# Embedding lookup, pairwise bilinear feature interactions and a three-layer dense network

A Trainium2 kernel in raw Bass, and a series of changes to it. Each change is traced through the code, then its result is given.

The kernel looks up 39 embeddings for 512 samples: eight small tables through one-hot matmuls on the tensor engine, the other 31 through indirect DMAs issued by GpSimd. Each gathered feature is split into a high and a low part in `e_parts`, stacked through the PSUM tensor `spare` into `e_stack(f)`, and every four features are also transposed into `e_blk`. The 95 entries of `CHUNKS` multiply a stacked feature by pair weights into `t_ps`, the vector engine multiplies by `e_blk` into `prod`, and select matmuls sum the products into `z_ps` and then `z`. The first dense layer is built in twelve `layer1` steps that share `spare`, and closing loops finish the network. The sync, scalar, vector and tensor engines walk the one list `STEPS`, and counting semaphores such as `spare_filled`, `spare_out`, `prod_ready` and `summed` order them.

## The inputs

The reference program's inputs, by name, type and shape:

~~~text
dense_ctx: float32 [512, 16]
ids: int32 [512, 39]
tbl_0: float32 [125000, 32]
tbl_1: float32 [1000, 32]
tbl_2: float32 [1250, 32]
tbl_3: float32 [1000, 32]
tbl_4: float32 [1250, 32]
tbl_5: float32 [1250, 32]
tbl_6: float32 [12500, 32]
tbl_7: float32 [1250, 32]
tbl_8: float32 [1250, 32]
tbl_9: float32 [125000, 32]
tbl_10: float32 [1250, 32]
tbl_11: float32 [12500, 32]
tbl_12: float32 [1250, 32]
tbl_13: float32 [12500, 32]
tbl_14: float32 [12500, 32]
tbl_15: float32 [125000, 32]
tbl_16: float32 [1250, 32]
tbl_17: float32 [1000, 32]
tbl_18: float32 [125000, 32]
tbl_19: float32 [125000, 32]
tbl_20: float32 [1250, 32]
tbl_21: float32 [1250, 32]
tbl_22: float32 [12500, 32]
tbl_23: float32 [1250, 32]
tbl_24: float32 [1000, 32]
tbl_25: float32 [12500, 32]
tbl_26: float32 [1000, 32]
tbl_27: float32 [12500, 32]
tbl_28: float32 [1000, 32]
tbl_29: float32 [125000, 32]
tbl_30: float32 [1000, 32]
tbl_31: float32 [12500, 32]
tbl_32: float32 [1250, 32]
tbl_33: float32 [1250, 32]
tbl_34: float32 [1000, 32]
tbl_35: float32 [1250, 32]
tbl_36: float32 [12500, 32]
tbl_37: float32 [12500, 32]
tbl_38: float32 [1000, 32]
W_top1: float32 [757, 512]
b_top1: float32 [512]
W_top2: float32 [512, 256]
b_top2: float32 [256]
W_top3: float32 [256, 1]
L0_rec_w: float32 [32, 741, 32]
~~~

## The kernel

This version passes the check below.

~~~python
import concourse.bass as bass
from concourse import mybir
from contextlib import ExitStack
F = 39
D = 32
B = 512
P = 128
BT = B // P
Q = P // D
NBLK = (F + Q - 1) // Q
ROWS = [125000, 1000, 1250, 1000, 1250, 1250, 12500, 1250, 1250, 125000, 1250, 12500, 1250, 12500, 12500, 125000, 1250,
        1000, 125000, 125000, 1250, 1250, 12500, 1250, 1000, 12500, 1000, 12500, 1000, 125000, 1000, 12500, 1250, 1250,
        1000, 1250, 12500, 12500, 1000]
KH = 125
NHOT = 2
HOT = sorted(range(F), key=lambda f: ROWS[f])[:Q * NHOT]
ORDER = HOT + [f for f in range(F) if f not in HOT]
J = [max(ROWS[ORDER[Q * n + q]] for q in range(Q)) // KH for n in range(NHOT)]
JMAX = max(J)
NPAIR = F * (F - 1) // 2
DENSE = 16
H1, H2 = 512, 256
def pair_index(i, j):
    return i * F - i * (i + 1) // 2 + (j - i - 1)
def plan():
    chunks = []
    for f in range(F):
        n = f // Q
        cross = [(m, [(f, tuple(range(Q)))]) for m in range(n)]
        for m in range(0, n - 1, 2):
            chunks.append((f, cross[m:m + 2]))
        if n % 2:
            if f % 2:
                chunks.append((f, [(n - 1, [(f - 1, tuple(range(Q)))]), cross[n - 1]]))
            elif f == F - 1:
                chunks.append((f, [cross[n - 1], (n, [(Q * n + 1, (0,)), (Q * n + 2, (1,)), (Q * n, (2,))])]))
        if f % Q == Q - 1:
            a = Q * n
            chunks.append((f, [(n, [(a + 1, (0, 2, 3))]), (n, [(a + 2, (0,)), (a, (3,)), (a + 3, (2,))])]))
    return chunks
CHUNKS = plan()
TILES = [t for _, tiles in CHUNKS for t in tiles]
PARTS = [(m, f, qs) for m, parts in TILES for f, qs in parts]
NT, NW = len(TILES), len(PARTS)
FIRST_TILE = [sum(len(t) for _, t in CHUNKS[:k]) for k in range(len(CHUNKS) + 1)]
FIRST_PART = [sum(len(p) for _, t in CHUNKS[:k] for _, p in t) for k in range(len(CHUNKS) + 1)]
PIECE = 16
NPIECE = (NW + PIECE - 1) // PIECE
WC = PIECE * P // Q
ROWS_T = P // Q
KT = (NT + ROWS_T - 1) // ROWS_T
NBATCH = (NT + Q - 1) // Q
TBUF, WRING, EHL, NAT = 3, 3, 3, 3
PRODS = 5
FLUSH = (2, 4, 5)
def z_row(t, q):
    return t // ROWS_T, D * (t % Q) + Q * ((t % ROWS_T) // Q) + q
def batch_of(t):
    return t // Q
def last_chunk_of(batch):
    last = min(Q * batch + Q, NT) - 1
    return next(k for k in range(len(CHUNKS)) if FIRST_TILE[k + 1] > last)
def steps():
    out = [("table", 0)]
    piece = 0
    for n in range(NHOT):
        stacks = [("feature", Q * (n - 1) + q) for q in range(Q)] if n else []
        for j in range(J[n]):
            if stacks and j % 2 == 0:
                out.append(stacks.pop(0))
            out.append(("slice", n, j))
            if n + 1 < NHOT and j == 3:
                out.append(("table", n + 1))
            if j % W_SLICES == W_SLICES - 1:
                out.append(("weights", piece))
                piece += 1
        out += stacks + [("picked", n)]
    layer1 = [(done, (use, m)) for use, done in enumerate(FLUSH) for m in range(H1 // P)]
    next_layer1 = 0
    first_use = [next((k for k, c in enumerate(CHUNKS) if any(g == f for _, p in c[1] for g, _ in p)), len(CHUNKS))
                 for f in range(F)]
    need = [min(first_use[f:]) for f in range(F)]
    split, stack = Q * NHOT, Q * (NHOT - 1)
    def stacked():
        nonlocal stack
        out.append(("feature", stack))
        stack += 1
        if stack > Q * NHOT and (stack % Q == 0 or stack == F):
            out.append(("block", (stack - 1) // Q))
    for k in range(len(CHUNKS)):
        while split < F and need[split] <= k + AHEAD_SPLIT:
            if split - stack >= EHL - 1:
                stacked()
            else:
                out.append(("split", split))
                split += 1
        while stack < F and need[stack] <= k + AHEAD_STACK:
            stacked()
        if piece < NPIECE and k % W_CHUNKS == 0:
            out.append(("weights", piece))
            piece += 1
        out.append(("chunk", k))
        if layer1 and k >= max(last_chunk_of(layer1[0][0] * ROWS_T // Q - 1) + 5, next_layer1):
            out.append(("layer1", *layer1.pop(0)[1]))
            next_layer1 = k + LAYER1_GAP
    for _, unit in layer1:
        out.append(("layer1", *unit))
    return out
LAYER1_GAP = 3
W_SLICES = 4
TOP_AT = 30
W_CHUNKS = 2
WBUF = 2
AHEAD_SPLIT = 7
AHEAD_STACK = 3
STEPS = steps()
SPARE = [s for s in STEPS if s[0] in ("feature", "block", "layer1")]
USE = {s: n for n, s in enumerate(SPARE)}
def tower(nc, dense_t, ids_t, tables, hot_ids, hot_rows, pick_c, w_dense, w1_z, w1_dense, b1_t, w2_t, b2_t, w3_t, ident_c, select_c, out):
    fp32 = mybir.dt.float32
    fp32r = mybir.dt.float32r
    bf16 = mybir.dt.bfloat16
    fp16 = mybir.dt.float16
    int32 = mybir.dt.int32
    ALU = mybir.AluOpType
    ACT = mybir.ActivationFunctionType
    w_split = nc.dram_tensor("w_split", (NPIECE, 2, P, WC), fp32, kind="Internal").ap()
    ctx = ExitStack()
    with ctx:
        def sb(name, shape, dt=fp32):
            return ctx.enter_context(nc.sbuf_tensor(name, shape, dt))
        def sem(name):
            return ctx.enter_context(nc.semaphore(name))
        ids = sb("ids_sb", [P, (F - Q * NHOT) * BT], mybir.dt.int32)
        e_nat = sb("e_nat", [P, NAT, BT, Q, D])
        e_parts = sb("e_parts", [P, EHL, BT, 2, 2, D], fp32r)
        e_stack_hot = sb("e_stack_hot", [P, Q * NHOT, B], fp32r)
        e_blk = sb("e_blk", [P, NBLK, B])
        w_raw = sb("w_raw", [P, WBUF, WC])
        w_parts = sb("w_parts", [P, WBUF, 2, WC], fp32r)
        w_ring = sb("w_ring", [P, WRING, PIECE, P], fp32r)
        prod = sb("prod", [P, PRODS, 2, B])
        z = sb("z", [P, KT, B])
        w1 = sb("w1", [P, KT, H1])
        w1d = sb("w1d", [DENSE, H1])
        dense = sb("dense", [DENSE, B])
        w2 = sb("w2", [P, H1 // P, H2])
        w3 = sb("w3", [P, H2 // P])
        b1 = sb("b1", [P, H1 // P])
        b2 = sb("b2", [P, H2 // P])
        h1 = sb("h1", [P, H1 // P, B])
        h2 = prod[:, 0]
        y = prod[0:1, 1, 0, :]
        ident = sb("ident", [P, P])
        select = sb("select", [P, 2 * D - Q])
        ident_r = sb("ident_r", [P, P], fp32r)
        with ExitStack() as early:
            def early_sb(name, shape, dt):
                return early.enter_context(nc.sbuf_tensor(name, shape, dt))
            table = early_sb("table", [KH, NHOT, Q, JMAX, D], fp32)
            table_parts = early_sb("table_parts", [KH, 2, 3, Q, JMAX, D], bf16)
            hot_ids_16 = early_sb("hot_ids_16", [KH, 2, Q * B], fp16)
            row_of = early_sb("row_of", [KH, NHOT * JMAX], fp32)
            pick_in = early_sb("pick_in", [P, 2, P], fp32)
            pick = early_sb("pick", [P, 2, P], fp32r)
            e_high_t = early_sb("e_high_t", [P, B], fp32r)
            e_low_t = early_sb("e_low_t", [P, B], fp32r)
        e_stack_late = sb("e_stack_late", [P, F - Q * NHOT, B], fp32r)
        hot_ids_in = [a[0:KH, 0:Q, :].rearrange("p a b -> p (a b)").bitcast(int32) for a in (h1, w1)]
        onehot = z[0:KH].rearrange("p a b -> p (a b)").bitcast(bf16).rearrange("p (a b) -> p a b", a=KT // 2)
        def e_stack(f):
            return e_stack_hot[:, f, :] if f < Q * NHOT else e_stack_late[:, f - Q * NHOT, :]
        t_ps = [ctx.enter_context(nc.psum_tensor(f"t_ps{i}", [P, 2, B], fp32)) for i in range(TBUF)]
        z_ps = ctx.enter_context(nc.psum_tensor("z_ps", [P, B], fp32))
        spare = ctx.enter_context(nc.psum_tensor("spare", [P, B], fp32))
        h1_ps = [t_ps[m // 2][:, m % 2, :] for m in range(H1 // P)]
        h2_ps = [t_ps[2][:, m, :] for m in range(H2 // P)]
        y_ps = z_ps[0:1, :]
        ids_in = sem("ids_in")
        row_of_in = sem("row_of_in")
        consts_in = sem("consts_in")
        top_in = sem("top_in")
        table_in = [sem(f"table_in{n}") for n in range(NHOT)]
        hot_ids_arrived = [sem(f"hot_ids_arrived{n}") for n in range(2)]
        pick_ready = sem("pick_ready")
        table_high = sem("table_high")
        table_rest = sem("table_rest")
        table_mid = sem("table_mid")
        table_low = sem("table_low")
        hot_ids_ready = sem("hot_ids_ready")
        onehot_ready = sem("onehot_ready")
        onehot_used = sem("onehot_used")
        picked_out = sem("picked_out")
        hot_high = sem("hot_high")
        hot_low = sem("hot_low")
        gathered = [sem(f"gathered{f}") for f in range(F)]
        pad_zeroed = sem("pad_zeroed")
        e_high = sem("e_high")
        e_low = sem("e_low")
        spare_filled = sem("spare_filled")
        spare_out = sem("spare_out")
        w_raw_in = [sem(f"w_raw_in{i}") for i in range(WBUF)]
        w_high = sem("w_high")
        w_low = sem("w_low")
        w_saved = [sem(f"w_saved{i}") for i in range(WBUF)]
        w_loaded = [sem(f"w_loaded{i}") for i in range(WRING)]
        t_ready = sem("t_ready")
        prod_ready = sem("prod_ready")
        summed = sem("summed")
        z_out = sem("z_out")
        h1_sum = sem("h1_sum")
        h1_added = sem("h1_added")
        h1_ready = sem("h1_ready")
        h2_sum = sem("h2_sum")
        h2_ready = sem("h2_ready")
        y_sum = sem("y_sum")
        y_ready = sem("y_ready")
        y_stored = sem("y_stored")
        def rows_twice(f):
            rows = e_nat[:, f // Q % NAT, :, f % Q, :]
            return bass.AP(rows.tensor, rows.offset, [rows.ap[0], rows.ap[1], [0, 2], rows.ap[2]])
        block = ctx.enter_context(nc.Block())
        @block.gpsimd
        def _(pool):
            nc.gpsimd.memset(e_blk[P - D:P, NBLK - 1, :], 0.0).then_inc(pad_zeroed, 1)
            pool.wait_ge(ids_in, 16)
            def gather(f):
                if f % Q == 0 and f // Q >= NAT + NHOT:
                    pool.wait_ge(spare_filled, USE["block", f // Q - NAT] + 1)
                for bt in range(BT):
                    at = (f - Q * NHOT) * BT + bt
                    pool.indirect_dma_start(
                        out=e_nat[:, f // Q % NAT, bt, f % Q, :], out_offset=None, in_=tables[ORDER[f]],
                        in_offset=bass.IndirectOffsetOnAxis(ap=ids[:, at:at + 1], axis=0),
                    ).then_inc(gathered[f], 16)
            for f in range(Q * NHOT, F):
                gather(f)
        @block.sync
        def _(sp):
            def raw(i):
                sp.dma_start(w_raw[:, i % WBUF, :], w_dense[i]).then_inc(w_raw_in[i % WBUF], 16)
            def load(i):
                sp.wait_ge(w_saved[i % WBUF], 16 * (i // WBUF + 1))
                if i >= WRING:
                    last = PIECE * (i - WRING + 1)
                    sp.wait_ge(t_ready, next(k for k in range(len(CHUNKS)) if FIRST_PART[k + 1] >= last) + 1)
                for s in range(2):
                    piece = w_split[i, s]
                    twice = bass.AP(piece.tensor, piece.offset, [[0, 2], [Q * WC, D], [1, Q * WC]])
                    sp.dma_start(w_ring[2 * D * s:2 * D * (s + 1), i % WRING].bitcast(fp32).rearrange("p a b -> p (a b)"),
                                 twice).then_inc(w_loaded[i % WRING], 16)
            def hot(n):
                for q in range(Q):
                    rows = tables[ORDER[Q * n + q]].rearrange("(p j) x -> p j x", p=KH)
                    sp.dma_start(table[:, n, q, 0:rows.shape[1], :], rows).then_inc(table_in[n], 16)
                every = hot_ids[n]
                every = bass.AP(every.tensor, every.offset, [[0, KH], [1, Q * B]])
                sp.dma_start(hot_ids_in[n % 2], every).then_inc(hot_ids_arrived[n % 2], 16)
            sp.dma_start(ids[:], ids_t).then_inc(ids_in, 16)
            hot(0)
            sp.dma_start(row_of[:], hot_rows).then_inc(row_of_in, 16)
            hot(1)
            sp.dma_start(pick_in[:], pick_c).then_inc(consts_in, 16)
            raw(0)
            sp.dma_start(ident[:], ident_c).then_inc(consts_in, 16)
            sp.dma_start(select[:], select_c).then_inc(consts_in, 16)
            raw(1)
            loaded = 0
            for step in STEPS:
                if step[0] == "weights":
                    i = step[1]
                    sp.wait_ge(w_high, i + 1)
                    sp.wait_ge(w_low, i + 1)
                    sp.dma_start(w_split[i].rearrange("s p x -> p s x"),
                                 w_parts[:, i % WBUF].bitcast(fp32)).then_inc(w_saved[i % WBUF], 16)
                    if i + WBUF < NPIECE:
                        raw(i + WBUF)
                    if loaded < min(i, WRING):
                        load(loaded)
                        loaded += 1
                elif step[0] == "chunk":
                    if WRING <= loaded < NPIECE and FIRST_PART[step[1]] >= PIECE * (loaded - WRING + 1):
                        load(loaded)
                        loaded += 1
                    if step[1] == TOP_AT:
                        sp.wait_ge(hot_ids_ready, NHOT)
                        for tile, source in ((w1, w1_z), (w1d, w1_dense), (dense, dense_t), (w2, w2_t), (w3, w3_t),
                                             (b1, b1_t), (b2, b2_t)):
                            sp.dma_start(tile[:], source).then_inc(top_in, 16)
            sp.wait_ge(y_ready, 1)
            sp.dma_start(out.rearrange("b o -> o b"), y).then_inc(y_stored, 16)
            sp.wait_ge(y_stored, 16)
        @block.scalar
        def _(act):
            z_taken = 0
            top_waited = False
            def take_z():
                nonlocal z_taken
                last = min(ROWS_T // Q * (z_taken + 1), NBATCH)
                act.wait_ge(summed, last)
                nc.scalar.copy(z[:, z_taken, :], z_ps[:]).then_inc(z_out, 1)
                z_taken += 1
            for step in STEPS:
                if step[0] == "weights":
                    i = step[1]
                    act.wait_ge(w_raw_in[i % WBUF], 16 * (i // WBUF + 1))
                    if i >= WBUF:
                        act.wait_ge(w_saved[i % WBUF], 16 * (i // WBUF))
                    nc.scalar.copy(w_parts[:, i % WBUF, 0, :], w_raw[:, i % WBUF, :]).then_inc(w_high, 1)
                elif step[0] == "split":
                    f = step[1]
                    act.wait_ge(gathered[f], 16 * BT)
                    if f >= Q * NHOT + EHL:
                        act.wait_ge(spare_filled, USE["feature", f - EHL] + 1)
                    nc.scalar.copy(e_parts[:, f % EHL, :, :, 0, :], rows_twice(f)).then_inc(e_high, 1)
                elif step[0] == "feature":
                    f = step[1]
                    act.wait_ge(spare_filled, USE[step] + 1)
                    nc.scalar.copy(e_stack(f), spare[:]).then_inc(spare_out, 1)
                elif step[0] == "table":
                    n = step[1]
                    act.wait_ge(table_in[n], 16 * Q)
                    if n >= 2:
                        act.wait_ge(onehot_used, sum(J[:n - 1]))
                    part = [table_parts[:, n % 2, i, :, 0:J[n], :] for i in range(3)]
                    nc.scalar.copy(part[0], table[:, n, :, 0:J[n], :]).then_inc(table_high, 1)
                    act.wait_ge(table_rest, n + 1)
                    nc.scalar.copy(part[1], table[:, n, :, 0:J[n], :]).then_inc(table_mid, 1)
                elif step[0] == "picked":
                    n = step[1]
                    act.wait_ge(onehot_used, sum(J[:n + 1]))
                    nc.scalar.copy(e_blk[:, n, :], z_ps[:]).then_inc(picked_out, 1)
                    act.wait_ge(picked_out, n + 1)
                    if n:
                        act.wait_ge(spare_filled, USE["feature", Q * n - 1] + 1)
                    nc.scalar.copy(e_high_t[:], e_blk[:, n, :]).then_inc(hot_high, 1)
                elif step[0] == "block":
                    n = step[1]
                    rows = min(F - Q * n, Q) * D
                    act.wait_ge(spare_filled, USE[step] + 1)
                    nc.scalar.copy(e_blk[0:rows, n, :], spare[0:rows, :]).then_inc(spare_out, 1)
                elif step[0] == "layer1" and step[1] == 0:
                    m = step[2]
                    if not top_waited:
                        act.wait_ge(top_in, 16 * 7)
                        top_waited = True
                    act.wait_ge(spare_filled, USE[step] + 1)
                    nc.scalar.activation(h1[:, m, :], spare[:], ACT.Identity, bias=b1[:, m:m + 1]).then_inc(spare_out, 1)
                elif step[0] == "chunk":
                    if z_taken < KT - 1 and step[1] >= last_chunk_of(ROWS_T // Q * (z_taken + 1) - 1) + 3:
                        take_z()
            while z_taken < KT:
                take_z()
            for m in range(H1 // P):
                act.wait_ge(h1_added, m + 1)
                nc.scalar.activation(h1[:, m, :], h1[:, m, :], ACT.Relu).then_inc(h1_ready, 1)
            for m in range(H2 // P):
                act.wait_ge(h2_sum, m + 1)
                nc.scalar.activation(h2[:, m, :], h2_ps[m], ACT.Relu, bias=b2[:, m:m + 1]).then_inc(h2_ready, 1)
            act.wait_ge(y_sum, 1)
            nc.scalar.copy(y, y_ps).then_inc(y_ready, 1)
        @block.vector
        def _(dve):
            dve.wait_ge(pad_zeroed, 1)
            for step in STEPS:
                if step[0] == "table":
                    n = step[1]
                    dve.wait_ge(hot_ids_arrived[n % 2], 16 * (n // 2 + 1))
                    nc.vector.tensor_copy(hot_ids_16[:, n % 2, :], hot_ids_in[n % 2]).then_inc(hot_ids_ready, 1)
                    part = [table_parts[:, n % 2, i, :, 0:J[n], :] for i in range(3)]
                    rest = table[:, n, :, 0:J[n], :]
                    dve.wait_ge(table_high, n + 1)
                    nc.vector.tensor_tensor(rest, rest, part[0], ALU.subtract).then_inc(table_rest, 1)
                    dve.wait_ge(table_mid, n + 1)
                    nc.vector.tensor_tensor(part[2], rest, part[1], ALU.subtract).then_inc(table_low, 1)
                elif step[0] == "slice":
                    n, j = step[1:]
                    if (n, j) == (0, 0):
                        dve.wait_ge(row_of_in, 16)
                    dve.wait_ge(hot_ids_ready, n + 1)
                    at = sum(J[:n]) + j
                    if at >= KT // 2:
                        dve.wait_ge(onehot_used, at - KT // 2 + 1)
                    nc.vector.tensor_scalar(onehot[:, at % (KT // 2), :], hot_ids_16[:, n % 2, :],
                                            row_of[:, n * JMAX + j:n * JMAX + j + 1], None,
                                            ALU.is_equal).then_inc(onehot_ready, 1)
                elif step[0] == "picked":
                    n = step[1]
                    if n == 0:
                        dve.wait_ge(consts_in, 16 * 3)
                        nc.vector.tensor_copy(ident_r[:], ident[:])
                        nc.vector.tensor_copy(pick[:], pick_in[:]).then_inc(pick_ready, 1)
                    dve.wait_ge(hot_high, n + 1)
                    nc.vector.tensor_tensor(e_low_t[:], e_blk[:, n, :], e_high_t[:].bitcast(fp32),
                                            ALU.subtract).then_inc(hot_low, 1)
                elif step[0] == "weights":
                    i = step[1]
                    dve.wait_ge(w_high, i + 1)
                    nc.vector.tensor_tensor(w_parts[:, i % WBUF, 1, :], w_raw[:, i % WBUF, :],
                                            w_parts[:, i % WBUF, 0, :].bitcast(fp32), ALU.subtract).then_inc(w_low, 1)
                elif step[0] == "split":
                    f = step[1]
                    dve.wait_ge(e_high, f - Q * NHOT + 1)
                    nc.vector.tensor_tensor(e_parts[:, f % EHL, :, :, 1, :], rows_twice(f),
                                            e_parts[:, f % EHL, :, :, 0, :].bitcast(fp32), ALU.subtract).then_inc(e_low, 1)
                elif step[0] == "chunk":
                    k = step[1]
                    tiles = CHUNKS[k][1]
                    first, n = tiles[0][0], len(tiles)
                    by = e_blk[:, first:first + 2, :]
                    if tiles[-1][0] == first:
                        by = e_blk[:, first:first + 1, :].to_broadcast([P, n, B])
                    dve.wait_ge(t_ready, k + 1)
                    if tiles[-1][0] < NHOT:
                        dve.wait_ge(picked_out, tiles[-1][0] + 1)
                    else:
                        dve.wait_ge(spare_out, USE["block", tiles[-1][0]] + 1)
                    if k >= PRODS:
                        dve.wait_ge(summed, batch_of(FIRST_TILE[k - PRODS + 1] - 1) + 1)
                    nc.vector.tensor_tensor(prod[:, k % PRODS, 0:n, :], t_ps[k % TBUF][:, 0:n, :], by,
                                            ALU.mult).then_inc(prod_ready, 1)
                elif step[0] == "layer1" and step[1] > 0:
                    m = step[2]
                    dve.wait_ge(spare_filled, USE[step] + 1)
                    nc.vector.tensor_tensor(h1[:, m, :], spare[:], h1[:, m, :], ALU.add).then_inc(spare_out, 1)
            for m in range(H1 // P):
                dve.wait_ge(h1_sum, m + 1)
                nc.vector.tensor_tensor(h1[:, m, :], h1_ps[m], h1[:, m, :], ALU.add).then_inc(h1_added, 1)
        @block.tensor
        def _(pe):
            batches = 0
            def sums(upto):
                nonlocal batches
                while batches < NBATCH and last_chunk_of(batches) < upto:
                    b = batches
                    pe.wait_ge(prod_ready, last_chunk_of(b) + 1)
                    per = ROWS_T // Q
                    if b == 0:
                        pe.wait_ge(picked_out, NHOT)
                    elif b % per == 0:
                        pe.wait_ge(z_out, b // per)
                    for t in range(Q * b, min(Q * b + Q, NT)):
                        k = next(k for k in range(len(CHUNKS)) if FIRST_TILE[k + 1] > t)
                        g, at = t % Q, Q * (b % per)
                        last = nc.tensor.matmul(z_ps[D * g:D * (g + 1), :], select[:, D - Q - at:2 * D - Q - at],
                                                prod[:, k % PRODS, t - FIRST_TILE[k], :],
                                                start=(b % per == 0), stop=(b % per == per - 1 or t + Q >= NT))
                    last.then_inc(summed, 1)
                    batches += 1
            def spare_free(step):
                if USE[step]:
                    pe.wait_ge(spare_out, USE[step])
            stacks = 0
            top_waited = False
            for step in STEPS:
                if step[0] == "slice":
                    n, j = step[1:]
                    pe.wait_ge(table_low, n + 1)
                    if n and j == 0:
                        pe.wait_ge(picked_out, n)
                    at = sum(J[:n]) + j
                    pe.wait_ge(onehot_ready, at + 1)
                    for i in range(3):
                        for q in range(Q):
                            last = nc.tensor.matmul(z_ps[D * q:D * (q + 1), :], table_parts[:, n % 2, i, q, j, :],
                                                    onehot[:, at % (KT // 2), q * B:(q + 1) * B],
                                                    start=(j == 0 and i == 0), stop=(j == J[n] - 1 and i == 2))
                    last.then_inc(onehot_used, 1)
                elif step[0] == "feature" and step[1] < Q * NHOT:
                    f = step[1]
                    if f == 0:
                        pe.wait_ge(pick_ready, 1)
                    pe.wait_ge(hot_low, f // Q + 1)
                    spare_free(step)
                    rows = slice(D * (f % Q), D * (f % Q + 1))
                    nc.tensor.matmul(spare[:], pick[rows, 0, :], e_high_t[rows, :], start=True, stop=False)
                    nc.tensor.matmul(spare[:], pick[rows, 1, :], e_low_t[rows, :], start=False,
                                     stop=True).then_inc(spare_filled, 1)
                elif step[0] == "feature":
                    f = step[1]
                    pe.wait_ge(e_low, f - Q * NHOT + 1)
                    spare_free(step)
                    for bt in range(BT):
                        parts = e_parts[:, f % EHL, bt].rearrange("p r s x -> p (r s x)")
                        last = nc.tensor.matmul(spare[:, bt * P:(bt + 1) * P], parts, ident_r[:], start=True, stop=True)
                    last.then_inc(spare_filled, 1)
                elif step[0] == "block":
                    n = step[1]
                    fs = min(F - Q * n, Q)
                    spare_free(step)
                    for bt in range(BT):
                        last = nc.tensor.transpose(spare[0:fs * D, bt * P:(bt + 1) * P],
                                                   e_nat[:, n % NAT, bt, 0:fs, :].rearrange("p f x -> p (f x)"), ident[:])
                    last.then_inc(spare_filled, 1)
                elif step[0] == "layer1":
                    use, m = step[1:]
                    cols = slice(m * P, (m + 1) * P)
                    if not top_waited:
                        pe.wait_ge(top_in, 16 * 7)
                        top_waited = True
                    spare_free(step)
                    pe.wait_ge(z_out, FLUSH[use])
                    kts = range(FLUSH[use - 1] if use else 0, FLUSH[use])
                    if use == 0:
                        nc.tensor.matmul(spare[:], w1d[:, cols], dense[:], start=True, stop=False)
                    for kt in kts:
                        last = nc.tensor.matmul(spare[:], w1[:, kt, cols], z[:, kt, :],
                                                start=(use > 0 and kt == kts[0]), stop=(kt == kts[-1]))
                    last.then_inc(spare_filled, 1)
                elif step[0] == "chunk":
                    k = step[1]
                    sums(k - TBUF + 1)
                    if k >= TBUF:
                        pe.wait_ge(prod_ready, k - TBUF + 1)
                    part = FIRST_PART[k]
                    for n, (m, parts) in enumerate(CHUNKS[k][1]):
                        for at, (f, qs) in enumerate(parts):
                            i = part // PIECE
                            if part % PIECE == 0:
                                pe.wait_ge(w_loaded[i % WRING], 32 * (i // WRING + 1))
                            if USE["feature", f] + 1 > stacks:
                                stacks = USE["feature", f] + 1
                                pe.wait_ge(spare_out, stacks)
                            last = nc.tensor.matmul(t_ps[k % TBUF][:, n, :], w_ring[:, i % WRING, part % PIECE, :],
                                                    e_stack(f), start=(at == 0), stop=(at == len(parts) - 1))
                            part += 1
                    last.then_inc(t_ready, 1)
            sums(len(CHUNKS))
            pe.wait_ge(z_out, KT)
            for m in range(H1 // P):
                for kt in range(FLUSH[-1], KT):
                    last = nc.tensor.matmul(h1_ps[m], w1[:, kt, m * P:(m + 1) * P], z[:, kt, :],
                                            start=(kt == FLUSH[-1]), stop=(kt == KT - 1))
                last.then_inc(h1_sum, 1)
            for kt in range(H1 // P):
                pe.wait_ge(h1_ready, kt + 1)
                for m in range(H2 // P):
                    last = nc.tensor.matmul(h2_ps[m], w2[:, kt, m * P:(m + 1) * P], h1[:, kt, :],
                                            start=(kt == 0), stop=(kt == H1 // P - 1))
                    if kt == H1 // P - 1:
                        last.then_inc(h2_sum, 1)
            for m in range(H2 // P):
                pe.wait_ge(h2_ready, m + 1)
                last = nc.tensor.matmul(y_ps, w3[:, m:m + 1], h2[:, m, :], start=(m == 0), stop=(m == H2 // P - 1))
            last.then_inc(y_sum, 1)
def lay_out(inputs):
    import numpy as np
    def array(name):
        return np.ascontiguousarray(inputs[name])
    arrays = {f"tbl_{f}": array(f"tbl_{f}") for f in range(F)}
    ids = array("ids")[:, ORDER]
    arrays["hot_ids"] = np.ascontiguousarray(ids.T[:Q * NHOT].reshape(NHOT, Q * B))
    arrays["ids"] = np.ascontiguousarray(ids.reshape(BT, P, F).transpose(1, 2, 0)[:, Q * NHOT:].reshape(P, -1))
    arrays["dense"] = np.ascontiguousarray(array("dense_ctx").T)
    w = array("L0_rec_w")
    parts = np.zeros((D, NPIECE * PIECE, Q, D), w.dtype)
    for n, (m, f, qs) in enumerate(PARTS):
        for q in qs:
            a, b = ORDER[f], ORDER[Q * m + q]
            parts[:, n, q, :] = w[:, pair_index(b, a), :] if b < a else w[:, pair_index(a, b), :].T
    arrays["w"] = np.ascontiguousarray(parts.reshape(D, NPIECE, Q * WC).transpose(1, 0, 2).reshape(NPIECE, P, WC))
    w1 = array("W_top1")
    w1_z = np.zeros((P, KT, H1), w1.dtype)
    for t, (m, parts_) in enumerate(TILES):
        kt = z_row(t, 0)[0]
        for f, qs in parts_:
            for q in qs:
                a, b = ORDER[f], ORDER[Q * m + q]
                w1_z[z_row(t, q)[1], kt] = w1[pair_index(min(a, b), max(a, b))]
    arrays["w1_z"] = w1_z
    arrays["w1_dense"] = np.ascontiguousarray(w1[NPAIR:])
    arrays["b1"] = np.ascontiguousarray(array("b_top1").reshape(H1 // P, P).T)
    arrays["w2"] = np.ascontiguousarray(array("W_top2").reshape(H1 // P, P, H2).transpose(1, 0, 2))
    arrays["b2"] = np.ascontiguousarray(array("b_top2").reshape(H2 // P, P).T)
    arrays["w3"] = np.ascontiguousarray(array("W_top3").reshape(H2 // P, P).T)
    arrays["ident"] = np.eye(P, dtype=np.float32)
    select = np.zeros((P, 2 * D - Q), np.float32)
    for q in range(Q):
        select[D * q:D * (q + 1), D - Q + q] = 1.0
    arrays["select"] = select
    row_of = np.zeros((KH, NHOT, JMAX), np.float32)
    for n in range(NHOT):
        row_of[:, n, :J[n]] = np.arange(KH * J[n]).reshape(KH, J[n])
    arrays["hot_rows"] = row_of.reshape(KH, NHOT * JMAX)
    pick = np.zeros((Q, D, 2, 2, 2, D), np.float32)
    for s in range(2):
        for x in range(D):
            pick[:, x, s, :, s, x] = 1.0
    arrays["pick"] = pick.reshape(P, 2, P)
    return arrays
def kernel(**inputs):
    import concourse.bacc as _bacc
    from concourse import mybir as _mybir
    from concourse.bass_utils import run_bass_kernel_spmd as _run
    nc = _bacc.Bacc("TRN2", target_bir_lowering=False, num_devices=1)
    arrays = {f"in_{name}": a for name, a in lay_out(inputs).items()}
    aps = {name: nc.dram_tensor(name, a.shape, _mybir.dt.from_np(a.dtype), kind="ExternalInput").ap()
           for name, a in arrays.items()}
    out = nc.dram_tensor("out_y", (B, 1), _mybir.dt.float32, kind="ExternalOutput").ap()
    tower(nc, aps["in_dense"], aps["in_ids"], [aps[f"in_tbl_{f}"] for f in range(F)],
          aps["in_hot_ids"], aps["in_hot_rows"], aps["in_pick"], aps["in_w"], aps["in_w1_z"],
          aps["in_w1_dense"], aps["in_b1"], aps["in_w2"], aps["in_b2"], aps["in_w3"], aps["in_ident"],
          aps["in_select"], out)
    r = _run(nc, [arrays], core_ids=[0])
    return r.results[0]["out_y"]
~~~

## The check

Each version is built for the chip and then run in the instruction-level simulator with its race detector on. The run must end, and the outputs must be finite and agree with the reference within bounds. A version can fail by a data race (a PSUM bank conflict among them), a semaphore race, a deadlock, NaN or inf, wrong values, a read of memory that it has not written, or a refusal by the build. The simulator fills memory that was never written with NaN and refuses most reads of bytes that still belong to an earlier tile.

## Change 1, to the kernel above

~~~diff
--- before.py
+++ after.py
@@ -106,13 +106,13 @@
     for _, unit in layer1:
         out.append(("layer1", *unit))
     return out
-LAYER1_GAP = 3
+LAYER1_GAP = 4
 W_SLICES = 4
 TOP_AT = 30
 W_CHUNKS = 2
 WBUF = 2
-AHEAD_SPLIT = 7
-AHEAD_STACK = 3
+AHEAD_SPLIT = 5
+AHEAD_STACK = 2
 STEPS = steps()
 SPARE = [s for s in STEPS if s[0] in ("feature", "block", "layer1")]
 USE = {s: n for n, s in enumerate(SPARE)}
~~~

The change raises LAYER1_GAP from 3 to 4 and lowers AHEAD_SPLIT from 7 to 5 and AHEAD_STACK from 3 to 2, which moves steps within STEPS. Two things are to be checked: whether every `split` can get its `gathered[f]` from blocks placed earlier in STEPS, and whether the last `layer1` add into `h1` is ordered by a semaphore before the closing vector loop reads it.

Before `split` f is appended, the guard `if split - stack >= EHL - 1:` has called `stacked()` until `stack` is at least f - 1, whatever `AHEAD_SPLIT` is. The gather of f = 20 waits for block 2, which is emitted when `stack` reaches 12, and at `split` 20 `stack` is at least 19. The margin is the same at 24, 28, 32 and 36, so each `gathered[f]` can arrive.

`CHUNKS` has 95 entries. The units of use 2 start at chunk 84, and a gap of 4 puts three behind 84, 88 and 92. The fourth would need k = 96, so the final loop appends `("layer1", 2, 3)` behind chunk 94.

Its add writes `h1[:, 3, :]` one vector instruction after the last product. Ahead of `h1_sum`, PE waits for `spare_out` 58 and `prod_ready` 95, and both counts end at or before that product. The closing add for m = 3 waits for `h1_sum` 4 and reads the slice unordered: a data race. The Trainium skill's page "VectorE: DVE Perf Modes" says one intervening instruction removes such a stale read; three intervene, but the detector still asks for a semaphore.

Verdict: it fails with a data race.

Result: the version failed with a data race.

~~~text
RaceCondition: Single-core race (core 0)
READ(h1) without proper synchronization with prior op WRITE(h1) which is DVE instruction #174, but this READ is only synchronized with DVE instructions through #173.
Prior Instruction I-1394 : DVE TensorTensor wait:S[spare_filled]>=59 out=[dt.float32@h1_set+1536:[[2048, 128], [1, 512]]] in=[dt.float32@spare_set:[[512, 128], [1, 512]], dt.float32@h1_set+1536:[[2048, 128], [1, 512]]] op=AluOpType.add  update:S[spare_out]++1
Current Instruction I-1402 : DVE TensorTensor wait:S[h1_sum]>=4 out=[dt.float32@h1_set+1536:[[2048, 128], [1, 512]]] in=[dt.float32@t_ps1_set+512:[[1024, 128], [1, 512]], dt.float32@h1_set+1536:[[2048, 128], [1, 512]]] op=AluOpType.add  update:S[h1_added]++1
~~~

## Change 2, to the kernel above

~~~diff
--- before.py
+++ after.py
@@ -106,13 +106,13 @@
     for _, unit in layer1:
         out.append(("layer1", *unit))
     return out
-LAYER1_GAP = 3
+LAYER1_GAP = 2
 W_SLICES = 4
 TOP_AT = 30
 W_CHUNKS = 2
 WBUF = 2
-AHEAD_SPLIT = 7
-AHEAD_STACK = 3
+AHEAD_SPLIT = 5
+AHEAD_STACK = 2
 STEPS = steps()
 SPARE = [s for s in STEPS if s[0] in ("feature", "block", "layer1")]
 USE = {s: n for n, s in enumerate(SPARE)}
~~~

The change lowers LAYER1_GAP from 3 to 2, AHEAD_SPLIT from 7 to 5 and AHEAD_STACK from 3 to 2, so the steps interleave differently. Two things are to be checked: whether each vector add into `h1` is ordered by a semaphore before the next access to that slice, and whether every `feature` and `block` step still precedes the chunks that read `e_stack(f)` and `e_blk`.

With a gap of 2, the units of use 1 follow chunks 68, 70, 72 and 74, and those of use 2 follow 84, 86, 88 and 90. A use-1 add increments `spare_out`. The use-2 fill for the same m runs behind `pe.wait_ge(spare_out, USE[step])`, and its add waits for that fill through `spare_filled`. Behind the add at chunk 90 the strict-FIFO vector queue still carries the products of chunks 91 to 94. PE waits for `prod_ready` 95 in `sums(len(CHUNKS))` before it raises `h1_sum`, so each closing add is ordered, and `h1_added` orders the ReLU after it.

`need` is a suffix minimum of `first_use`, so it never falls. Before chunk k, `while stack < F and need[stack] <= k + AHEAD_STACK:` has stacked every feature first used by chunk k. `stacked()` emits block n directly behind feature 4n + 3, or behind 38 for block 9. The first reader of block n is the chunk that pairs its features among themselves, which also needs that feature stacked. Blocks 0 and 1 come from the `picked` steps, ahead of chunk 0. Both operands precede their chunks.

Verdict: it passes the check.

Result: the version passed the check.

## Change 3, on top of change 2

~~~diff
--- before.py
+++ after.py
@@ -106,9 +106,9 @@
     for _, unit in layer1:
         out.append(("layer1", *unit))
     return out
-LAYER1_GAP = 2
+LAYER1_GAP = 3
 W_SLICES = 4
-TOP_AT = 30
+TOP_AT = 12
 W_CHUNKS = 2
 WBUF = 2
 AHEAD_SPLIT = 5
@@ -136,8 +136,6 @@
         e_parts = sb("e_parts", [P, EHL, BT, 2, 2, D], fp32r)
         e_stack_hot = sb("e_stack_hot", [P, Q * NHOT, B], fp32r)
         e_blk = sb("e_blk", [P, NBLK, B])
-        w_raw = sb("w_raw", [P, WBUF, WC])
-        w_parts = sb("w_parts", [P, WBUF, 2, WC], fp32r)
         w_ring = sb("w_ring", [P, WRING, PIECE, P], fp32r)
         prod = sb("prod", [P, PRODS, 2, B])
         z = sb("z", [P, KT, B])
@@ -157,6 +155,8 @@
         with ExitStack() as early:
             def early_sb(name, shape, dt):
                 return early.enter_context(nc.sbuf_tensor(name, shape, dt))
+            w_raw = early_sb("w_raw", [P, WBUF, WC], fp32)
+            w_parts = early_sb("w_parts", [P, WBUF, 2, WC], fp32r)
             table = early_sb("table", [KH, NHOT, Q, JMAX, D], fp32)
             table_parts = early_sb("table_parts", [KH, 2, 3, Q, JMAX, D], bf16)
             hot_ids_16 = early_sb("hot_ids_16", [KH, 2, Q * B], fp16)
~~~

The change sets LAYER1_GAP to 3 and TOP_AT to 12, and allocates `w_raw` and `w_parts` inside the `early` scope. Two things are to be checked: whether the earlier load of `w1` comes after the last read of `hot_ids_in`, and whether every use of `w_raw` and `w_parts` is over before `e_stack_late` is written at the bytes that scope gives back.

`hot_ids_in[1]` is `w1[0:KH, 0:Q, :]` under another type, and its reader is the `tensor_copy` that increments `hot_ids_ready`. There are two such copies, one per table step. At chunk 12 the sync engine executes `sp.wait_ge(hot_ids_ready, NHOT)`, a wait for 2, ahead of the DMA into `w1`. The earlier load is ordered.

`w_raw` is the first tensor of `early`, so its slot 0, 2048 bytes per partition, lies under `e_stack_late[:, 0, :]`, the row of feature 8. At k = 1 `split` 10 is due (`need` 6) and `split - stack` is 10 - 8 = 2, so feature 8 is emitted ahead of chunk 1. Weight pieces 5 to 13 still have steps at chunks 2 to 18.

At weights step 4, ahead of chunk 0, sync issues `raw(6)` into slot 0, which takes `w_raw_in[0]` to 64. The scalar engine has waited for 48, piece 4's count; its wait for 64 stands at chunk 4. Its copy into `e_stack(8)` waits for `spare_filled` 9, which says nothing of that DMA, so both write the same bytes: a data race. Feature 9 over slot 1 repeats the fault, later in scalar order.

Verdict: it fails with a data race.

Result: the version failed with a data race.

~~~text
RaceCondition: Single-core race (core 0)
WRITE(e_stack_late) without proper synchronization with prior op WRITE(w_raw) that updates w_raw_in0 to 64, but this WRITE only waited on w_raw_in0 >= 48. The prior op is SDMA packets on HWDGE queue of SP (qSPDynamicHW) engines 0,1,2,3,4,5,6,7,8,9,10,11,12,13,14,15 (#32 on engine 0).
Prior Instruction I-478 :  SP DMACopy out=[dt.float32@w_raw_set:[[1024, 128], [1, 512]]] in=[dt.float32@in_w_set+393216:[[512, 128], [1, 512]]] queue=qSPDynamicHW mode=Copy oob_is_err=True cce_op=AluOpType.bypass single_packet=False ant_dge_precooked=True  update:S[w_raw_in0]+=16
Current Instruction I-621 : ACT TensorCopy wait:S[spare_filled]>=9 out=[dt.float32r@e_stack_late_set:[[15872, 128], [1, 512]]] in=[dt.float32@spare_set:[[512, 128], [1, 512]]]  update:S[spare_out]++1
~~~

## Change 4, on top of change 2

~~~diff
--- before.py
+++ after.py
@@ -106,12 +106,12 @@
     for _, unit in layer1:
         out.append(("layer1", *unit))
     return out
-LAYER1_GAP = 2
+LAYER1_GAP = 3
 W_SLICES = 4
 TOP_AT = 30
 W_CHUNKS = 2
 WBUF = 2
-AHEAD_SPLIT = 5
+AHEAD_SPLIT = 4
 AHEAD_STACK = 2
 STEPS = steps()
 SPARE = [s for s in STEPS if s[0] in ("feature", "block", "layer1")]
~~~

The change raises LAYER1_GAP from 2 to 3 and lowers AHEAD_SPLIT from 5 to 4, leaving AHEAD_STACK at 2. Two things are to be checked: whether every feature is split before the step that stacks it and stacked before its first chunk, and whether the last `layer1` add into `h1` is ordered by a semaphore before the final vector loop reads that slice.

`need[f]` is the minimum of `first_use` over f and all later features, so it never falls. Before chunk k the split loop takes every f with `need[f] <= k + 4`, and the stack loop then takes every f with `need[f] <= k + 2`, a subset. Feature 12, first used by chunk 9, falls due for splitting at k = 5 and for stacking at k = 7. The `stacked()` call inside the split loop runs only when `split - stack` is at least 2, so its feature is already split or is one of the hot eight, which need none. Splitting precedes stacking, and stacking precedes the first chunk.

Use 2 falls due at `last_chunk_of(39) + 5` = 84, and a gap of 3 places its units behind chunks 84, 87, 90 and 93. Chunk 94 remains, so the product of chunk 94 follows the last `layer1` add into `h1[:, 3, :]` on the strict-FIFO vector queue and brings `prod_ready` to 95. For batch 47, `pe.wait_ge(prod_ready, last_chunk_of(b) + 1)` waits for that 95 ahead of the matmuls that raise `h1_sum`. The closing add for m = 3 waits for `h1_sum` 4, so its read is covered.

Verdict: it passes the check.

Result: the version passed the check.

## Change 5, to the kernel above

~~~diff
--- before.py
+++ after.py
@@ -111,7 +111,7 @@
 TOP_AT = 30
 W_CHUNKS = 2
 WBUF = 2
-AHEAD_SPLIT = 7
+AHEAD_SPLIT = 5
 AHEAD_STACK = 3
 STEPS = steps()
 SPARE = [s for s in STEPS if s[0] in ("feature", "block", "layer1")]
~~~

The change lowers AHEAD_SPLIT from 7 to 5, so features are split into `e_parts` closer to the chunks that use them. Two things are to be checked: whether each `e_parts` slot is read by its `feature` matmuls before a later split overwrites it, and whether the gathers' wait on `spare_filled` for an `e_nat` slot can be met before the scalar engine waits on `gathered`.

`e_parts` has `EHL` = 3 slots, so `split` f overwrites the slot of feature f - 3. PE reads that slot in four matmuls and attaches `spare_filled` to the last; the Trainium skill's page "TensorE: Matmul & The Clock Gate" has matmuls complete in program order, so the count covers all four. The scalar engine executes `act.wait_ge(spare_filled, USE["feature", f - EHL] + 1)` ahead of the high half, and the vector engine writes the low half behind `e_high`. When `split` f is appended `split - stack` is below 2, so features through f - 2 stand earlier and the wait can be met. The slot is read before it is reused.

`e_nat` has `NAT` = 3 block slots, so the gathers of f = 20, 24, 28, 32 and 36 wait for blocks 2 to 6. Block 2 has `USE` 12, behind features 0 to 11, and its gather waits for 13. At `split` 20 `stack` is at least 19, while block 2 was emitted at 12; at `split` 36 `stack` is at least 35, while block 6 was emitted at 28. The scalar engine has already made every release that these fills need when it waits on `gathered`.

Verdict: it passes the check.

Result: the version passed the check.
